# A change to a kernel

A Trainium2 kernel in raw Bass. Each change is traced through the code before it is run; then its result is given, and at the end why.

## The inputs

From the reference program:

~~~python
kernel_name = 'mk_dlrm_tower_d1_rec_r8_78c79f'
~~~

The reference program's inputs, by name, type and shape:

~~~text
dense_ctx: float32 [2048, 16]
ids: int32 [2048, 32]
tbl_0: float32 [1250, 64]
tbl_1: float32 [1250, 64]
tbl_2: float32 [125000, 64]
tbl_3: float32 [1250, 64]
tbl_4: float32 [1250, 64]
tbl_5: float32 [1250, 64]
tbl_6: float32 [1000, 64]
tbl_7: float32 [12500, 64]
tbl_8: float32 [1000, 64]
tbl_9: float32 [1000, 64]
tbl_10: float32 [1250, 64]
tbl_11: float32 [125000, 64]
tbl_12: float32 [125000, 64]
tbl_13: float32 [12500, 64]
tbl_14: float32 [12500, 64]
tbl_15: float32 [12500, 64]
tbl_16: float32 [12500, 64]
tbl_17: float32 [1000, 64]
tbl_18: float32 [1000, 64]
tbl_19: float32 [1250, 64]
tbl_20: float32 [1000, 64]
tbl_21: float32 [1250, 64]
tbl_22: float32 [1250, 64]
tbl_23: float32 [12500, 64]
tbl_24: float32 [1000, 64]
tbl_25: float32 [12500, 64]
tbl_26: float32 [1000, 64]
tbl_27: float32 [12500, 64]
tbl_28: float32 [1000, 64]
tbl_29: float32 [1000, 64]
tbl_30: float32 [1000, 64]
tbl_31: float32 [1000, 64]
W_top1: float32 [512, 512]
b_top1: float32 [512]
W_top2: float32 [512, 256]
b_top2: float32 [256]
W_top3: float32 [256, 1]
~~~

## The kernel

This version passes the check below. Parts that the changes do not touch are left out, as marked.

~~~python
from contextlib import ExitStack
import numpy as np
import concourse.bass as bass
from concourse import mybir
F32 = mybir.dt.float32
BF16 = mybir.dt.bfloat16
I32 = mybir.dt.int32
U32 = mybir.dt.uint32
ALU = mybir.AluOpType
ACT = mybir.ActivationFunctionType
AX = mybir.AxisListType
P = 128
BATCH = 2048
D = 64
TILES = BATCH // P
GROUPS = 4
GT = TILES // GROUPS
GB = GT * P
# ... lines 19 to 36 stand in the diff
PACKS_B = -(-(NSMALL - 2 * PACKS_A) // 2)
PACKS = PACKS_A + PACKS_B
NA, NB = 2 * PACKS_A, NSMALL - 2 * PACKS_A
SROWS = PACKS_A * QA + PACKS_B * QB
CA_COLS = NA * QA
SCOLS = CA_COLS + NB * QB
SCOLS_PAD = 2 * SROWS
# ... lines 44 to 51 stand in the diff
ONE = 3 * NSTREAM
assert FROWS <= FPAD
FEAT_BATCHES = [(0, GT), (GT, TILES - GT)]
FEAT_BANKS = [(0, 0, GT), (1, 0, GT), (0, GT, 6), (0, GT + 6, 6), (1, GT, 6), (1, GT + 6, 6)]
FEAT_NEEDS = [1, 2, 3, 3, 4, 4]
FEAT_BESIDE = {9: (2, 3), 12: (4, 5)}
DENSE = 16
H1, H2 = 512, 256
K1 = FIELDS * (FIELDS - 1) // 2 + DENSE
# ... lines 61 to 88 stand in the diff
    ctx = ExitStack()
    with ctx:
        def sb(name, shape, dt):
            return ctx.enter_context(nc.sbuf_tensor(name, shape, dt))
        def ps(name, shape, dt=F32):
# ... lines 94 to 117 stand in the diff
        rest = sb("rest", [P, SROWS], F32)
        parts = sb("parts", [P, 3, SCOLS_PAD], BF16)
        msums = sb("msums", [P, QM], F32)
# ... lines 121 to 136 stand in the diff
        prods = sb("prods", [P, TILES * QM], F32)
        prod = prods[:, 0:GT * SCOLS].rearrange("p (t c) -> p t c", t=GT)
        prodm = prods[:, :].rearrange("p (t q) -> p t q", t=TILES)
        s = sb("s", [P, TILES, FIELDS], F32)
        dense_sb = sb("dense_sb", [P, TILES, DENSE], F32)
        zT = sb("zT", [P, 2, KE, GB], F32)
        w1_sb = sb("w1_sb", [P, K1 // P, H1], F32)
        w2_sb = sb("w2_sb", [P, H1 // P, H2], F32)
        w3_sb = sb("w3_sb", [P, H2 // P], F32)
        b1_sb = sb("b1_sb", [P, MT1], F32)
        b2_sb = sb("b2_sb", [P, MT2], F32)
        y_sb = sb("y_sb", [P, TILES], F32)
        psD = ps("psD", [P, 3, 512])
        psL = ps("psL", [P, 2, 512])
        psZ = ps("psZ", [P, 1, 512])
        psH = ps("psH", [P, 2, 512])
        psY = psL[:, 0, 0:TILES]
        d_ids = sem("d_ids")
        d_q = sem("d_q")
# ... lines 156 to 167 stand in the diff
        chain = sem("chain")
        feat_ready = sem("feat_ready")
        featT_done = sem("featT_done")
        featT_copied = sem("featT_copied")
        dist_done = sem("dist_done")
        hot_done = sem("hot_done")
        small_summed = sem("small_summed")
        mid_summed = sem("mid_summed")
        parts_ready = sem("parts_ready")
# ... lines 177 to 183 stand in the diff
        zT_done = sem("zT_done")
        zT_copied = sem("zT_copied")
        h_done = sem("h_done")
        part_copied = sem("part_copied")
        h1_added = sem("h1_added")
        h1_ready = sem("h1_ready")
        h2_ready = sem("h2_ready")
        y_done = sem("y_done")
        y_copied = sem("y_copied")
        def z_bank(u, c):
            return psZ[:, 0, :] if u < GROUPS or c == 0 else psD[:, 0, :]
        block = ctx.enter_context(nc.Block())
        @block.sync
# ... lines 197 to 222 stand in the diff
            sp.wait_ge(d_out, 16)
        @block.gpsimd
        def _(pool):
            pool.memset(ident[:, :], 0.0).then_inc(ident_zero, 1)
            pool.memset(identb[:, :], 0.0).then_inc(ident_zero, 1)
            pool.wait_ge(ident_zero, 2)
            for m in (identb, ident):
# ... lines 230 to 255 stand in the diff
                act.activation((featAT, featBT)[which][:, t0 * P:(t0 + nt) * P],
                               psH[0:FPAD, i % 2, :].bitcast(BF16)[:, 0:nt * P], ACT.Copy).then_inc(featT_copied, 1)
            def indicator(dst, cols, tiles=None):
                nonlocal n
                act.wait_ge(dist_done, n + 1)
# ... lines 261 to 263 left out
                act.activation(dst, src, ACT.Relu, bias=1.0, scale=-1.0).then_inc(hot_done, 1)
                n += 1
            def small_hot(g, i):
# ... lines 267 to 280 stand in the diff
                    indicator(maskm[:, k % 2, (i - GROUPS) * GT:(i - GROUPS + 1) * GT, :], GT * QM, GT)
            def copy_zT(u, c):
                if u >= 2:
                    act.wait_ge(h_done, l1_done(u - 2))
                act.wait_ge(zT_done, u * KE + c + 1)
                act.activation(zT[:, u % 2, c, :], z_bank(u, c), ACT.Copy).then_inc(zT_copied, 1)
            def early_part(u):
                for m in range(MT1):
                    for k, i in mid_hots_beside(u, m):
                        mid_hot(k, i)
                    act.wait_ge(h_done, MT1 * u + m + 1)
                    act.activation(h1part[:, u, m, :], psH[:, (MT1 * u + m) % 2, :], ACT.Identity,
                                   bias=b1_sb[:, m:m + 1]).then_inc(part_copied, 1)
                    if u + 1 < GROUPS and m >= MT1 - KE:
                        copy_zT(u + 1, m - (MT1 - KE))
# ... lines 296 to 302 stand in the diff
                    small_hot(g, i)
            act.wait_ge(d_vec, 48)
            for c in range(KE):
# ... lines 306 to 311 stand in the diff
                for m in range(MT1):
                    act.wait_ge(h1_added, MT1 * g + m + 1)
                    act.activation(h1T[:, g % 2, m, :], h1T[:, g % 2, m, :], ACT.Relu).then_inc(h1_ready, 1)
                if g >= 1:
                    act.wait_ge(y_done, g)
                for m in range(MT2):
                    n_h = l1_done(GROUPS + g) + m
                    act.wait_ge(h_done, n_h + 1)
                    act.activation(h2T[:, m, :], psH[:, n_h % 2, :], ACT.Relu,
                                   bias=b2_sb[:, m:m + 1]).then_inc(h2_ready, 1)
                    if m == 0 and g + 1 < GROUPS:
                        for c in range(KE):
# ... lines 324 to 327 left out
        def _(dve):
            v = nc.vector
            done = [0]
            def link(ins):
                done[0] += 1
                ins.then_inc(chain, 1)
                dve.wait_ge(chain, done[0])
            for ft in (featA, featB):
                v.memset(ft[:, :, ONE:FPAD], 1.0)
            link(v.memset(parts[:, :, :], 0.0))
            dve.wait_ge(d_ids, 16)
            dve.wait_ge(d_q, 16)
            def features(ft, t0, nt):
                x, x1, x2 = (ft[:, t0:t0 + nt, i * NSTREAM:(i + 1) * NSTREAM] for i in range(3))
# ... lines 342 to 344 left out
                v.tensor_tensor(x2, sq, x1, ALU.subtract).then_inc(feat_ready, 1)
            for b, (t0, nt) in enumerate(FEAT_BATCHES):
                tt = slice(t0, t0 + nt)
# ... lines 348 to 350 left out
                link(v.scalar_tensor_tensor(out=tmp[0][:, tt, :], in0=raw, scalar=0.5, in1=rq_b, op0=ALU.add,
                                            op1=ALU.mult))
                link(v.tensor_scalar(tmp[1][:, tt, :], tmp[0][:, tt, :], -0.5, MAGIC, ALU.add, ALU.add))
                link(v.tensor_scalar_add(hi, tmp[1][:, tt, :], -MAGIC))
                features(featA, t0, nt)
                link(v.tensor_tensor(tmp[0][:, tt, :], hi, q_b, ALU.mult))
                link(v.tensor_tensor(featB[:, tt, 0:NSTREAM], raw, tmp[0][:, tt, :], ALU.subtract))
                features(featB, t0, nt)
            def halves(i, half):
                pp = slice(half * HALF, (half + 1) * HALF)
                na = 2 * QA * PACKS_A
                return (parts[pp, i, 0:na].rearrange("p (k h q) -> p k h q", h=2, q=QA)[:, :, half, :],
                        parts[pp, i, na:SCOLS_PAD].rearrange("p (k h q) -> p k h q", h=2, q=QB)[:, :, half, :])
            def small_rows(x, half):
                pp = slice(half * HALF, (half + 1) * HALF)
                na = QA * PACKS_A
                return (x[pp, 0:na].rearrange("p (k q) -> p k q", q=QA),
                        x[pp, na:SROWS].rearrange("p (k q) -> p k q", q=QB))
            def split_small():
                for i, src in ((0, sums), (1, rest)):
                    for half in (0, 1):
                        for ab in (0, 1):
                            last = v.tensor_copy(halves(i, half)[ab], small_rows(src, half)[ab])
                    link(last)
                    for half in (0, 1):
                        dst = small_rows(rest, half) if i == 0 else halves(2, half)
                        for ab in (0, 1):
                            last = v.tensor_tensor(dst[ab], small_rows(src, half)[ab], halves(i, half)[ab],
                                                   ALU.subtract)
                    if i == 0:
                        link(last)
# ... lines 382 to 463 stand in the diff
                n = l1_done(GROUPS + g) - MT1 + m
                dve.wait_ge(h_done, n + 1)
                if g == 0 and m == 0:
# ... lines 467 to 472 stand in the diff
                v.reduce_sum(sums[:, rr], small_sb[:, rr, :], axis=AX.X).then_inc(small_summed, 1)
            dve.wait_ge(small_summed, CHUNKS)
# ... lines 475 to 506 stand in the diff
        def _(pe):
            t_ = nc.tensor
            pe.wait_ge(ident_ready, 2)
            def feat_bank(i):
                which, t0, nt = FEAT_BANKS[i]
# ... lines 512 to 514 left out
                o = psH[0:FPAD, i % 2, :].bitcast(BF16)
                for t in range(nt):
                    last = t_.transpose(o[:, t * P:(t + 1) * P], (featA, featB)[which][:, t0 + t, :], identb[:, :])
                last.then_inc(featT_done, 1)
            nd = 0
            def dist_bank():
                nonlocal nd
                if nd >= 3:
                    pe.wait_ge(hot_done, nd - 2)
                nd += 1
                return psD[:, (nd - 1) % 3, :]
# ... lines 526 to 552 stand in the diff
                    c0, c1 = pack_span(k)
                    for i in range(3):
# ... lines 555 to 583 stand in the diff
                    last = t_.transpose(z_bank(u, c)[:, t * P:(t + 1) * P], z[:, t, c * P:(c + 1) * P], ident[:, :])
                last.then_inc(zT_done, 1)
            def h_bank_free(n):
# ... lines 587 to 589 left out
                if r < MT1 * GROUPS:
                    pe.wait_ge(part_copied, r + 1)
                    return
                g, i = divmod(r - MT1 * GROUPS, MT1 + MT2)
                if i < MT1:
                    pe.wait_ge(h1_added, g * MT1 + i + 1)
                else:
                    pe.wait_ge(h2_ready, g * MT2 + i - MT1 + 1)
            def layer1(u, m):
                n = l1_done(u) - MT1 + m
                h_bank_free(n)
                k0 = 0 if u < GROUPS else KE
                for c in range(KE):
                    pe.wait_ge(zT_copied, u * KE + c + 1)
                    last = t_.matmul(psH[:, n % 2, :], w1_sb[:, k0 + c, m * P:(m + 1) * P], zT[:, u % 2, c, :],
                                     start=(c == 0), stop=(c == KE - 1))
                last.then_inc(h_done, 1)
            def layer2(g, m):
                n = l1_done(GROUPS + g) + m
                h_bank_free(n)
                for c in range(MT1):
                    pe.wait_ge(h1_ready, MT1 * g + c + 1)
                    last = t_.matmul(psH[:, n % 2, :], w2_sb[:, c, m * P:(m + 1) * P], h1T[:, g % 2, c, :],
                                     start=(c == 0), stop=(c == MT1 - 1))
# ... lines 614 to 627 stand in the diff
            pe.wait_ge(featT_copied, 2)
            for i in range(NI):
                if i in FEAT_BESIDE:
                    for bank in FEAT_BESIDE[i]:
# ... lines 632 to 652 stand in the diff
            for g in range(GROUPS):
                for m in range(MT1):
                    for k, i in mid_hots_beside(g, m):
                        mid_dist(k, i)
                    layer1(g, m)
                    if g == 0 and m == 1:
                        for t in range(2, GT):
                            small_pick(2, t)
                    if g == 0 and m == 2:
                        for t in range(GT):
# ... lines 663 to 675 stand in the diff
                    layer1(GROUPS + g, m)
                    if m == 0 and g >= 1:
                        layer3(g - 1)
                layer2(g, 0)
                if g + 1 < GROUPS:
                    for c in range(KE):
                        transposes(GROUPS + g + 1, c)
                layer2(g, 1)
            layer3(GROUPS - 1)
def lookup_constants(bf16):
    q = np.array(Q, np.float32)
# ... lines 687 to 693 stand in the diff
                c[ONE, col] = 4.0
                continue
# ... lines 696 to 698 left out
            high = float(np.float32(k * k).astype(bf16))
# ... lines 700 to 703 left out
    for pack in range(PACKS):
        for half in (0, 1):
            f = 2 * pack + half
            f_hot += [f if f < NSMALL else None] * HALF
            k_hot += list(range(HALF))
    for m in range(NMID):
        f_hot += [NSMALL + m] * P
        k_hot += list(range(P))
    f_mask = [f for f in range(NSTREAM) for _ in range(Q[f])]
    k_mask = [k for f in range(NSTREAM) for k in range(Q[f])]
    return qconst, columns(f_hot, k_hot), columns(f_mask, k_mask)
def kernel(**inputs):
# ... lines 716 to 719 left out
    def arr(name):
        return np.asarray(inputs[name])
    def padded(f, parts, q):
        t = arr(f"tbl_{f}")
        full = np.zeros((parts * q, D), t.dtype)
        full[:t.shape[0]] = t
        return full.reshape(parts, q * D)
    qconst, hotc, maskc = lookup_constants(ml_dtypes.bfloat16)
    small = []
    for pack in range(PACKS):
        q = QA if pack < PACKS_A else QB
        pair = [padded(SMALL[f], HALF, q) if f < NSMALL else np.zeros((HALF, q * D), np.float32)
# ... lines 732 to 752 stand in the diff
    arrays["w2"] = arr("W_top2").reshape(MT1, P, H2).transpose(1, 0, 2)
    arrays["b2"] = arr("b_top2").reshape(MT2, P).T
    arrays["w3"] = arr("W_top3").reshape(MT2, P).T
    arrays = {k: np.ascontiguousarray(a) for k, a in arrays.items()}
    nc = _bacc.Bacc("TRN2", target_bir_lowering=False, num_devices=1)
    ap = {k: nc.dram_tensor(f"in_{k}", a.shape, _mybir.dt.from_np(a.dtype), kind="ExternalInput").ap()
# ... lines 759 to 765 stand in the diff
~~~

## The check

Each version is built for the chip and then run in the instruction-level simulator with its race detector on. The run must end, and the outputs must be finite and agree with the reference within bounds. A version can fail by a data race, a semaphore race, a deadlock, NaN or inf, wrong values, a read of memory that it has not written, or a refusal by the build. The simulator fills memory that was never written with NaN and refuses most reads of bytes that still belong to an earlier tile.

## Change 1, to the kernel above

~~~diff
--- before.py
+++ after.py
@@ -19,18 +19,15 @@
 ROWS = [1250, 1250, 125000, 1250, 1250, 1250, 1000, 12500, 1000, 1000, 1250, 125000, 125000, 12500, 12500,
         12500, 12500, 1000, 1000, 1250, 1000, 1250, 1250, 12500, 1000, 12500, 1000, 12500, 1000, 1000, 1000, 1000]
 FIELDS = len(ROWS)
-NMID = 3
 SMALL = sorted((f for f in range(FIELDS) if ROWS[f] < 2000), key=lambda f: -ROWS[f])
 MIDDLE = [f for f in range(FIELDS) if 2000 <= ROWS[f] < 20000]
 LARGE = [f for f in range(FIELDS) if ROWS[f] >= 20000]
-GATHERED = LARGE + MIDDLE[NMID:]
-NSMALL = len(SMALL)
+NSMALL, NBIG, NMID = len(SMALL), len(LARGE), len(MIDDLE)
 NSTREAM = NSMALL + NMID
-NFIRST = 2
-NLAST = len(GATHERED) - NFIRST
-ORDER = SMALL + GATHERED[:NFIRST] + MIDDLE[:NMID - 1] + GATHERED[NFIRST:] + [MIDDLE[NMID - 1]]
-MID0 = NSMALL + NFIRST
-LAST0 = MID0 + NMID - 1
+ORDER = SMALL + LARGE + MIDDLE
+BIG0 = NSMALL
+MID0 = NSMALL + NBIG
+assert (NSMALL, NBIG, NMID) == (21, 3, 8)
 HALF = P // 2
 QA, QB = 20, 16
 PACKS_A = -(-sum(ROWS[f] > HALF * QB for f in SMALL) // 2)
@@ -44,8 +41,11 @@
 CHUNKS = 4
 CROWS = SROWS // CHUNKS
 QM = -(-12500 // P)
-SLOT = QM * D
-assert SROWS == 2 * QM and SROWS % CHUNKS == 0 and QA * HALF >= 1250 and QB * HALF >= 1000
+DH = D // 2
+SLOT = QM * DH
+NSLOT = 4
+assert SROWS == 2 * QM and CROWS * D == SLOT and SLOT <= 2 * 2048
+assert QA * HALF >= 1250 and QB * HALF >= 1000
 Q = [QA] * NA + [QB] * NB + [QM] * NMID
 FROWS = 3 * NSTREAM + 2
 FPAD = 96
@@ -61,28 +61,45 @@
 EARLY = K1 // 2
 KE = EARLY // P
 MT1, MT2 = H1 // P, H2 // P
-EARLY_J = next(j for j in range(FIELDS) if DENSE + (j + 1) * j // 2 >= EARLY)
-assert EARLY_J == NSMALL + 1 and K1 == 512 and KE == 2 and NMID == 3
 MAGIC = 1.5 * 2.0 ** 23
-def pair_col(j):
-    return DENSE + j * (j - 1) // 2
+def early_columns():
+    c = [(i, 10 + j) for i in range(10) for j in range(10)]
+    for a in (0, 10):
+        c += [(a + i, a + 5 + j) for i in range(5) for j in range(5)]
+    for d in range(1, 5):
+        c += [(5 * b + i, 5 * b + i + d) for b in range(4) for i in range(5 - d)]
+    c += [(i, 20) for i in range(20)]
+    c += [(i, 21) for i in range(21)]
+    return c + [(i, 22) for i in range(9)]
+def late_columns():
+    c = [(i, 22) for i in range(9, 22)] + [(i, 23) for i in range(23)]
+    c += [(i, MID0 + m) for m in range(NMID - 1) for i in range(MID0)]
+    c += [(24 + i, 27 + j) for i in range(3) for j in range(3)]
+    for d in (1, 2):
+        c += [(24 + 3 * b + i, 24 + 3 * b + i + d) for b in range(2) for i in range(3 - d)]
+    c += [(i, 30) for i in range(24, 30)]
+    return c + [(i, 31) for i in range(31)]
+C_RECT, C_SQ, C_DIAG, C_20, C_21, C_22 = 16, 116, 166, 206, 226, 247
+L_23, L_MID, L_RECT, L_DIAG, L_30, L_31 = 13, 36, 204, 213, 219, 225
+assert len(early_columns()) + DENSE == EARLY and len(late_columns()) == K1 - EARLY
+assert len(set(early_columns() + late_columns())) == K1 - DENSE
 def pack_span(k):
     if k < PACKS_A:
         return 2 * QA * k, 2 * QA * (k + 1)
     a = CA_COLS + 2 * QB * (k - PACKS_A)
     return a, min(a + 2 * QB, SCOLS)
-HOT_ORDER = [("small", g) for g in range(GROUPS)] + [("mid", k) for k in range(NMID)]
-PICK_ORDER = [("small", g) for g in range(GROUPS)] + [("mid", k) for k in range(NMID)]
-def hot_before(item):
-    return sum((PACKS + GT) if kind == "small" else 2 * GROUPS for kind, _ in HOT_ORDER[:HOT_ORDER.index(item)])
-def hot_after(item):
-    return hot_before(item) + ((PACKS + GT) if item[0] == "small" else 2 * GROUPS)
-def picks_after(item):
-    return GROUPS * (PICK_ORDER.index(item) + 1)
+NI = PACKS + GT
+SMALL_HOTS = GROUPS * NI
+SMALL_PICKS = TILES
+AHEAD = 40
+def mid_hots(k):
+    return SMALL_HOTS + 2 * GROUPS * k
+def mid_picks(k):
+    return SMALL_PICKS + GROUPS * k
 def mid_hots_beside(g, m):
-    k = (0, 1, NMID, 2)[g]
-    return [(k, i) for i in (2 * m, 2 * m + 1)] if k < NMID else []
-MID_PICKS = {(2, 1): 0, (2, 2): 1, (3, 3): 2}
+    return [(g, 2 * m), (g, 2 * m + 1)]
+MID_PICKS = {(1, 3): 0, (2, 3): 1, (3, 3): 2}
+PICKED_EARLY = len(MID_PICKS)
 def l1_done(u):
     return MT1 * (u + 1) if u < GROUPS else MT1 * GROUPS + (MT1 + MT2) * (u - GROUPS) + MT1
 def dlrm_tower(nc, dense, ids, qconst, hotc, maskc, small, mids, big, w1, b1, w2, b2, w3, out):
@@ -94,24 +111,25 @@
             return ctx.enter_context(nc.psum_tensor(name, shape, dt))
         def sem(name):
             return ctx.enter_context(nc.semaphore(name))
-        slots = sb("slots", [P, 2, SLOT], F32)
-        lot = sb("lot", [P, 2 * SLOT], F32)
+        slots = sb("slots", [P, NSLOT, SLOT], F32)
+        lot = sb("lot", [P, CHUNKS * SLOT], F32)
         small_sb = lot[:, :].rearrange("p (r d) -> p r d", d=D)
         h1part = lot[:, 0:MT1 * BATCH].rearrange("p (u m b) -> p u m b", u=GROUPS, m=MT1)
         h1T = lot[:, MT1 * BATCH:MT1 * BATCH + 2 * MT1 * GB].rearrange("p (u m b) -> p u m b", u=2, m=MT1)
         n_ft = TILES * FPAD // 2
-        featA, featB = (slots[:, 1, i * n_ft:(i + 1) * n_ft].bitcast(BF16).rearrange(
+        featA, featB = (slots[:, NSLOT - 1, i * n_ft:(i + 1) * n_ft].bitcast(BF16).rearrange(
             "p (t f) -> p t f", t=TILES) for i in (0, 1))
         n_id = TILES * NSTREAM
-        tmp = [slots[:, 0, i * n_id:(i + 1) * n_id].rearrange("p (t f) -> p t f", t=TILES) for i in range(3)]
-        h2T = slots[:, 1, 0:MT2 * GB].rearrange("p (m b) -> p m b", m=MT2)
-        zL = slots[:, 1, MT2 * GB:MT2 * GB + GT * EARLY].rearrange("p (t k) -> p t k", t=GT)
+        tmp = [slots[:, NSLOT - 1, 2 * n_ft + i * n_id:2 * n_ft + (i + 1) * n_id].rearrange(
+            "p (t f) -> p t f", t=TILES) for i in range(3)]
+        assert 2 * n_ft + 3 * n_id <= SLOT
+        h2T = slots[:, 0, 0:MT2 * GB].rearrange("p (m b) -> p m b", m=MT2)
         ids_sb = sb("ids_sb", [P, TILES, FIELDS], I32)
         q_sb = sb("q_sb", [P, 2, NSTREAM], F32)
         featAT = sb("featAT", [FPAD, BATCH], BF16)
         featBT = sb("featBT", [FPAD, BATCH], BF16)
-        hotc_sb = sb("hotc_sb", [FROWS, (PACKS + NMID) * P], BF16)
-        maskc_sb = sb("maskc_sb", [FROWS, SCOLS + NMID * QM], BF16)
+        hotc_sb = sb("hotc_sb", [FPAD, (PACKS + NMID) * P], BF16)
+        maskc_sb = sb("maskc_sb", [FPAD, SCOLS + NMID * QM], BF16)
         ident = sb("ident", [P, P], F32)
         identb = sb("identb", [P, P], BF16)
         sums = sb("sums", [P, SROWS], F32)
@@ -121,16 +139,13 @@
         mparts = sb("mparts", [P, 2, 3, QM], BF16)
         n_hot = PACKS * GB // 2
         area = sb("area", [P, 2 * n_hot], F32)
-        hot_at = (0, n_hot, 2 * SLOT - 2 * n_hot, 2 * SLOT - n_hot)
+        hot_at = (0, n_hot, CHUNKS * SLOT - 2 * n_hot, CHUNKS * SLOT - n_hot)
         assert hot_at[2] >= (GROUPS - 1) * MT1 * GB
         hots = [(area, area, lot, lot)[g][:, hot_at[g]:hot_at[g] + n_hot].bitcast(BF16).rearrange(
             "p (k b) -> p k b", k=PACKS) for g in range(GROUPS)]
         zE = area[:, 0:TILES * EARLY].rearrange("p (t k) -> p t k", t=TILES)
-        n_row = GT * NLAST * D
-        rows_even = sb("rows_even", [P, GT * NLAST, D], F32)
-        rows_odd = area[:, TILES * EARLY:TILES * EARLY + n_row].rearrange("p (r d) -> p r d", d=D)
-        rows = [rows_even, rows_odd]
-        rows_first = sb("rows_first", [P, TILES * NFIRST, D], F32)
+        zL = area[:, TILES * EARLY:TILES * EARLY + GT * EARLY].rearrange("p (t k) -> p t k", t=GT)
+        rows = sb("rows", [P, NBIG, TILES, D], F32)
         hotm = sb("hotm", [P, 2, BATCH], BF16)
         masks = sb("masks", [P, 2, GT, SCOLS], BF16)
         maskm = sb("maskm", [P, 2, TILES, QM], BF16)
@@ -156,12 +171,12 @@
         d_const = sem("d_const")
         d_dense = sem("d_dense")
         d_small = [sem(f"d_small{c}") for c in range(CHUNKS)]
-        d_mid = [sem(f"d_mid{k}") for k in range(NMID)]
+        d_half = [sem(f"d_half{i}") for i in range(NSLOT)]
+        d_sum = [sem(f"d_sum{i}") for i in range(NSLOT)]
         d_w1 = sem("d_w1")
         d_w2 = sem("d_w2")
         d_vec = sem("d_vec")
-        d_first = [sem(f"d_first{h}") for h in (0, 1)]
-        d_rows = [sem(f"d_rows{g}") for g in range(GROUPS)]
+        d_big = [[sem(f"d_big{f}_{g}") for g in range(GROUPS)] for f in range(NBIG)]
         d_out = sem("d_out")
         ident_zero = sem("ident_zero")
         ident_ready = sem("ident_ready")
@@ -177,7 +192,6 @@
         mparts_ready = sem("mparts_ready")
         picked = sem("picked")
         taken = sem("taken")
-        rows_summed = sem("rows_summed")
         zE_ready = sem("zE_ready")
         zL_body = sem("zL_body")
         zL_ready = sem("zL_ready")
@@ -197,26 +211,22 @@
         def _(sp):
             sp.dma_start(ids_sb[:, :, :], ids).then_inc(d_ids, 16)
             sp.dma_start(q_sb[:, :, :], qconst).then_inc(d_q, 16)
-            sp.dma_start(hotc_sb[:, :], hotc).then_inc(d_const, 16)
-            sp.dma_start(maskc_sb[:, :], maskc).then_inc(d_const, 16)
             for c in range(CHUNKS):
-                n = CROWS * D
-                sp.dma_start(lot[:, c * n:(c + 1) * n], small[:, c * n:(c + 1) * n]).then_inc(d_small[c], 16)
-            sp.wait_ge(featT_done, len(FEAT_BANKS))
+                sp.dma_start(lot[:, c * SLOT:(c + 1) * SLOT],
+                             small[:, c * SLOT:(c + 1) * SLOT]).then_inc(d_small[c], 16)
             for k in range(NMID):
-                if k == 1:
-                    sp.wait_ge(d_first[0], 16 * TILES // 2 * NFIRST)
-                    sp.wait_ge(d_first[1], 16 * TILES // 2 * NFIRST)
-                if k >= 2:
-                    sp.wait_ge(mid_summed, k - 1)
-                sp.dma_start(slots[:, k % 2, :], mids[k]).then_inc(d_mid[k], 16)
+                if k == NSLOT - 1:
+                    sp.wait_ge(featT_done, len(FEAT_BANKS))
+                if k >= NSLOT:
+                    sp.wait_ge(mid_summed, k - NSLOT + 1)
+                sp.dma_start(slots[:, k % NSLOT, :], mids[k][:, 0, :]).then_inc(d_half[k % NSLOT], 16)
                 if k == 0:
                     sp.dma_start(dense_sb[:, :, :], dense).then_inc(d_dense, 16)
                     sp.dma_start(b1_sb[:, :], b1).then_inc(d_vec, 16)
                     sp.dma_start(b2_sb[:, :], b2).then_inc(d_vec, 16)
                     sp.dma_start(w3_sb[:, :], w3).then_inc(d_vec, 16)
                     sp.dma_start(w1_sb[:, :, :], w1).then_inc(d_w1, 16)
-                if k == 2:
+                if k == NSLOT:
                     sp.dma_start(w2_sb[:, :, :], w2).then_inc(d_w2, 16)
             sp.wait_ge(y_copied, 1)
             sp.dma_start(out, y_sb[:, :]).then_inc(d_out, 16)
@@ -230,26 +240,44 @@
                 pool.affine_select(out=m[:, :], in_=m[:, :], compare_op=ALU.not_equal, fill=1.0, base=0,
                                    pattern=[[-1, P]], channel_multiplier=1).then_inc(ident_ready, 1)
             pool.wait_ge(d_ids, 16)
-            def gather(dst, f, t, landed):
+            def gather(f, t):
                 pool.indirect_dma_start(
-                    out=dst, out_offset=None, in_=big[f],
+                    out=rows[:, f, t, :], out_offset=None, in_=big[f],
                     in_offset=bass.IndirectOffsetOnAxis(
                         ap=ids_sb[:, t, NSTREAM + f:NSTREAM + f + 1].bitcast(U32), axis=0),
-                ).then_inc(landed, 16)
+                ).then_inc(d_big[f][t // GT], 16)
+            def add_half_rows(k):
+                i = k % NSLOT
+                pool.wait_ge(d_half[i], 16 * (k // NSLOT + 1))
+                pool.dma_start(slots[:, i, :], mids[k][:, 1, :], accum_op=ALU.add,
+                               max_dma_last_dim=2 * SLOT).then_inc(d_sum[i], 16)
+            for f in (0, 1):
+                for t in range(TILES // 2):
+                    gather(f, t)
+            for t in range(TILES // 2, TILES // 2 + GT):
+                gather(0, t)
+            add_half_rows(0)
+            add_half_rows(1)
+            pool.wait_ge(picked, SMALL_PICKS)
+            add_half_rows(2)
+            for t in range(TILES // 2 + GT, TILES):
+                gather(0, t)
+            for t in range(TILES // 2, TILES):
+                gather(1, t)
+            add_half_rows(3)
             for t in range(TILES):
-                for f in range(NFIRST):
-                    gather(rows_first[:, t * NFIRST + f, :], f, t, d_first[t // (TILES // 2)])
-            for g in range(GROUPS):
-                if g == 1:
-                    pool.wait_ge(picked, picks_after(("small", 1)))
-                if g >= 2:
-                    pool.wait_ge(rows_summed, g - 1)
-                for t in range(GT):
-                    for f in range(NLAST):
-                        gather(rows[g % 2][:, t * NLAST + f, :], NFIRST + f, g * GT + t, d_rows[g])
+                gather(2, t)
+                if t == 5:
+                    add_half_rows(4)
+                if t == 11:
+                    add_half_rows(5)
+            for k in range(6, NMID):
+                add_half_rows(k)
         @block.scalar
         def _(act):
             n = 0
+            act.dma_start(hotc_sb[:, :], hotc).then_inc(d_const, 16)
+            act.dma_start(maskc_sb[:, :], maskc).then_inc(d_const, 16)
             def copy_feat(i):
                 which, t0, nt = FEAT_BANKS[i]
                 act.wait_ge(featT_done, i + 1)
@@ -267,14 +295,14 @@
                 if g == 2 and i == 0:
                     act.wait_ge(small_summed, CHUNKS)
                 if g >= 2 and i == PACKS:
-                    act.wait_ge(taken, picks_after(("small", g - 2)))
+                    act.wait_ge(taken, GT * (g - 1))
                 if i < PACKS:
                     indicator(hots[g][:, i, :], GB)
                 else:
                     indicator(masks[:, g % 2, i - PACKS, :], SCOLS)
             def mid_hot(k, i):
                 if k >= 2 and i == 0:
-                    act.wait_ge(taken, picks_after(("mid", k - 2)))
+                    act.wait_ge(taken, mid_picks(k - 1))
                 if i < GROUPS:
                     indicator(hotm[:, k % 2, i * GB:(i + 1) * GB], GB)
                 else:
@@ -296,7 +324,7 @@
             for i in (0, 1):
                 copy_feat(i)
             for g in range(GROUPS):
-                for i in range(PACKS + GT):
+                for i in range(NI):
                     if g == 0 and i in FEAT_BESIDE:
                         for bank in FEAT_BESIDE[i]:
                             copy_feat(bank)
@@ -306,6 +334,9 @@
                 copy_zT(0, c)
             for g in range(GROUPS):
                 early_part(g)
+            for k in range(GROUPS, NMID):
+                for i in range(2 * GROUPS):
+                    mid_hot(k, i)
             for c in range(KE):
                 copy_zT(GROUPS, c)
             for g in range(GROUPS):
@@ -382,82 +413,103 @@
                     else:
                         last.then_inc(parts_ready, 1)
             def small_take(g):
-                dve.wait_ge(hot_done, hot_after(("small", g)))
+                dve.wait_ge(hot_done, NI * (g + 1))
                 for t in range(GT):
-                    n = picks_after(("small", g)) - GT + t
+                    n = g * GT + t
                     dve.wait_ge(picked, n + 1)
                     v.tensor_tensor(prod[:, t, :], psL[:, n % 2, 0:SCOLS], masks[:, g % 2, t, :],
                                     ALU.mult).then_inc(taken, 1)
-                dve.wait_ge(taken, picks_after(("small", g)))
+                dve.wait_ge(taken, GT * (g + 1))
                 tt = slice(g * GT, (g + 1) * GT)
                 v.reduce_sum(s[:, tt, 0:NA], prod[:, :, 0:CA_COLS].rearrange("p t (f q) -> p t f q", q=QA),
                              axis=AX.X)
                 link(v.reduce_sum(s[:, tt, NA:NSMALL],
                                   prod[:, :, CA_COLS:SCOLS].rearrange("p t (f q) -> p t f q", q=QB), axis=AX.X))
             def mid_sums(k):
-                dve.wait_ge(d_mid[k], 16)
-                v.reduce_sum(msums[:, :], slots[:, k % 2, :].rearrange("p (r d) -> p r d", d=D),
+                ms = msums[:, :]
+                dve.wait_ge(d_sum[k % NSLOT], 16 * (k // NSLOT + 1))
+                v.reduce_sum(ms, slots[:, k % NSLOT, :].rearrange("p (r d) -> p r d", d=DH),
                              axis=AX.X).then_inc(mid_summed, 1)
                 dve.wait_ge(mid_summed, k + 1)
                 if k >= 2:
-                    dve.wait_ge(picked, picks_after(("mid", k - 2)))
+                    dve.wait_ge(picked, mid_picks(k - 1))
                 mrest = rest[:, 0:QM]
-                link(v.tensor_copy(mparts[:, k % 2, 0, :], msums[:, :]))
-                link(v.tensor_tensor(mrest, msums[:, :], mparts[:, k % 2, 0, :], ALU.subtract))
+                link(v.tensor_copy(mparts[:, k % 2, 0, :], ms))
+                link(v.tensor_tensor(mrest, ms, mparts[:, k % 2, 0, :], ALU.subtract))
                 link(v.tensor_copy(mparts[:, k % 2, 1, :], mrest))
                 v.tensor_tensor(mparts[:, k % 2, 2, :], mrest, mparts[:, k % 2, 1, :],
                                 ALU.subtract).then_inc(mparts_ready, 1)
+            def mid_product(k, g):
+                n = mid_picks(k) + g
+                tt = slice(g * GT, (g + 1) * GT)
+                dve.wait_ge(picked, n + 1)
+                v.tensor_tensor(prodm[:, tt, :], psL[:, n % 2, 0:GT * QM].rearrange("p (t q) -> p t q", t=GT),
+                                maskm[:, k % 2, tt, :], ALU.mult).then_inc(taken, 1)
             def mid_take(k):
-                dve.wait_ge(hot_done, hot_after(("mid", k)))
+                dve.wait_ge(hot_done, mid_hots(k + 1))
                 for g in range(GROUPS):
-                    n = picks_after(("mid", k)) - GROUPS + g
-                    dve.wait_ge(picked, n + 1)
+                    mid_product(k, g)
+                dve.wait_ge(taken, mid_picks(k + 1))
+                link(v.reduce_sum(s[:, :, MID0 + k:MID0 + k + 1], prodm, axis=AX.X))
+            def last_take():
+                k = NMID - 1
+                dve.wait_ge(hot_done, mid_hots(k + 1))
+                for g in range(GROUPS):
+                    mid_product(k, g)
+                    dve.wait_ge(taken, mid_picks(k) + g + 1)
                     tt = slice(g * GT, (g + 1) * GT)
-                    v.tensor_tensor(prodm[:, tt, :], psL[:, n % 2, 0:GT * QM].rearrange("p (t q) -> p t q", t=GT),
-                                    maskm[:, k % 2, tt, :], ALU.mult).then_inc(taken, 1)
-                    if k == NMID - 1:
-                        dve.wait_ge(taken, n + 1)
-                        link(v.reduce_sum(s[:, tt, FIELDS - 1:FIELDS], prodm[:, tt, :], axis=AX.X))
-                        if g == 0:
-                            late_pairs(0, FIELDS - 1, FIELDS, zL_ready)
-                if k < NMID - 1:
-                    dve.wait_ge(taken, picks_after(("mid", k)))
-                    link(v.reduce_sum(s[:, :, MID0 + k:MID0 + k + 1], prodm, axis=AX.X))
-            def first_rows(h):
-                n_t = TILES // 2
-                dve.wait_ge(d_first[h], 16 * n_t * NFIRST)
-                link(v.reduce_sum(s[:, h * n_t:(h + 1) * n_t, NSMALL:MID0],
-                                  rows_first[:, h * n_t * NFIRST:(h + 1) * n_t * NFIRST, :].rearrange(
-                                      "p (t f) d -> p t f d", t=n_t), axis=AX.X))
-            def last_rows(g):
-                dve.wait_ge(d_rows[g], 16 * GT * NLAST)
-                v.reduce_sum(s[:, g * GT:(g + 1) * GT, LAST0:FIELDS - 1],
-                             rows[g % 2][:, :, :].rearrange("p (t f) d -> p t f d", t=GT),
-                             axis=AX.X).then_inc(rows_summed, 1)
-                dve.wait_ge(rows_summed, g + 1)
-            def early_z(h):
-                n_t = TILES // 2
-                tt = slice(h * n_t, (h + 1) * n_t)
-                if h == 0:
-                    dve.wait_ge(d_dense, 16)
+                    link(v.reduce_sum(s[:, tt, FIELDS - 1:FIELDS], prodm[:, tt, :], axis=AX.X))
+                    if g == 0:
+                        late_last(0)
+            def big_rows(f, g0, g1):
+                for g in range(g0, g1):
+                    dve.wait_ge(d_big[f][g], 16 * GT)
+                tt = slice(g0 * GT, g1 * GT)
+                link(v.reduce_sum(s[:, tt, BIG0 + f:BIG0 + f + 1], rows[:, f, tt, :], axis=AX.X))
+            def outer(dst, tt, i0, ni, j0, nj):
+                nt = tt.stop - tt.start
+                return v.tensor_tensor(dst.rearrange("p t (i j) -> p t i j", j=nj),
+                                       s[:, tt, i0:i0 + ni].unsqueeze(3).to_broadcast([P, nt, ni, nj]),
+                                       s[:, tt, j0:j0 + nj].unsqueeze(2).to_broadcast([P, nt, ni, nj]), ALU.mult)
+            def by_one(dst, tt, i0, ni, j):
+                nt = tt.stop - tt.start
+                return v.tensor_tensor(dst, s[:, tt, i0:i0 + ni],
+                                       s[:, tt, j:j + 1].to_broadcast([P, nt, ni]), ALU.mult)
+            def diagonal(dst, tt, i0, nb, b, d):
+                x = s[:, tt, i0:i0 + nb * b].rearrange("p t (k i) -> p t k i", i=b)
+                return v.tensor_tensor(dst.rearrange("p t (k i) -> p t k i", i=b - d),
+                                       x[:, :, :, 0:b - d], x[:, :, :, d:b], ALU.mult)
+            def early_small(tt):
                 v.tensor_copy(zE[:, tt, 0:DENSE], dense_sb[:, tt, :])
-                for j in range(1, EARLY_J + 1):
-                    n_i = min(j, EARLY - pair_col(j))
-                    last = v.tensor_tensor(zE[:, tt, pair_col(j):pair_col(j) + n_i], s[:, tt, 0:n_i],
-                                           s[:, tt, j:j + 1].to_broadcast([P, n_t, n_i]), ALU.mult)
-                last.then_inc(zE_ready, 1)
-            def late_pairs(g, j0, j1, ready):
+                outer(zE[:, tt, C_RECT:C_SQ], tt, 0, 10, 10, 10)
+                outer(zE[:, tt, C_SQ:C_SQ + 25], tt, 0, 5, 5, 5)
+                outer(zE[:, tt, C_SQ + 25:C_DIAG], tt, 10, 5, 15, 5)
+                c = C_DIAG
+                for d in range(1, 5):
+                    diagonal(zE[:, tt, c:c + 4 * (5 - d)], tt, 0, 4, 5, d)
+                    c += 4 * (5 - d)
+                by_one(zE[:, tt, C_20:C_21], tt, 0, 20, 20)
+            def early_big(tt):
+                by_one(zE[:, tt, C_21:C_22], tt, 0, 21, 21)
+                by_one(zE[:, tt, C_22:EARLY], tt, 0, 9, 22).then_inc(zE_ready, 1)
+            def late_body(g):
                 tt = slice(g * GT, (g + 1) * GT)
-                for j in range(j0, j1):
-                    i0 = max(0, EARLY - pair_col(j))
-                    c = pair_col(j) + i0 - EARLY
-                    last = v.tensor_tensor(zL[:, :, c:c + j - i0], s[:, tt, i0:j],
-                                           s[:, tt, j:j + 1].to_broadcast([P, GT, j - i0]), ALU.mult)
-                last.then_inc(ready, 1)
+                by_one(zL[:, :, 0:L_23], tt, 9, 13, 22)
+                by_one(zL[:, :, L_23:L_MID], tt, 0, 23, 23)
+                v.tensor_tensor(zL[:, :, L_MID:L_RECT].rearrange("p t (j i) -> p t j i", i=MID0),
+                                s[:, tt, MID0:FIELDS - 1].unsqueeze(3).to_broadcast([P, GT, NMID - 1, MID0]),
+                                s[:, tt, 0:MID0].unsqueeze(2).to_broadcast([P, GT, NMID - 1, MID0]), ALU.mult)
+                outer(zL[:, :, L_RECT:L_DIAG], tt, 24, 3, 27, 3)
+                diagonal(zL[:, :, L_DIAG:L_DIAG + 4], tt, 24, 2, 3, 1)
+                diagonal(zL[:, :, L_DIAG + 4:L_30], tt, 24, 2, 3, 2)
+                by_one(zL[:, :, L_30:L_31], tt, 24, 6, 30).then_inc(zL_body, 1)
+            def late_last(g):
+                tt = slice(g * GT, (g + 1) * GT)
+                by_one(zL[:, :, L_31:EARLY], tt, 0, 31, 31).then_inc(zL_ready, 1)
             def late_z(g):
                 dve.wait_ge(zT_done, KE * (GROUPS + g))
-                late_pairs(g, EARLY_J, FIELDS - 1, zL_body)
-                late_pairs(g, FIELDS - 1, FIELDS, zL_ready)
+                late_body(g)
+                late_last(g)
             def add_half(g, m):
                 if g >= 2 and m == 0:
                     dve.wait_ge(h_done, l1_done(GROUPS + g - 2) + MT2)
@@ -467,6 +519,7 @@
                     dve.wait_ge(part_copied, MT1 * GROUPS)
                 v.tensor_tensor(h1T[:, g % 2, m, :], psH[:, n % 2, :], h1part[:, g, m, :],
                                 ALU.add).then_inc(h1_added, 1)
+            first, second = slice(0, TILES // 2), slice(TILES // 2, TILES)
             for c in range(CHUNKS):
                 dve.wait_ge(d_small[c], 16)
                 rr = slice(c * CROWS, (c + 1) * CROWS)
@@ -475,32 +528,34 @@
             split_small()
             small_take(0)
             small_take(1)
-            first_rows(0)
-            early_z(0)
-            mid_sums(0)
+            dve.wait_ge(d_dense, 16)
+            early_small(first)
+            big_rows(0, 0, 2)
+            big_rows(1, 0, 2)
+            early_big(first)
             small_take(2)
             small_take(3)
-            first_rows(1)
-            early_z(1)
-            last_rows(0)
+            early_small(second)
+            mid_sums(0)
+            big_rows(0, 2, 4)
+            big_rows(1, 2, 4)
+            early_big(second)
             mid_sums(1)
             mid_take(0)
-            mid_take(1)
-            late_pairs(0, EARLY_J, FIELDS - 1, zL_body)
             for k in range(2, NMID):
                 mid_sums(k)
-                mid_take(k)
+                mid_take(k - 1)
+                if k == NMID - 2:
+                    big_rows(2, 0, 4)
+            late_body(0)
+            last_take()
             for g in range(GROUPS):
                 if 1 <= g < GROUPS - 2:
                     late_z(g + 1)
                 for m in range(MT1):
                     add_half(g, m)
-                    if g == 0 and m == 0:
-                        last_rows(1)
                     if g == 0 and m == 1:
                         late_z(1)
-                if g + 2 < GROUPS:
-                    last_rows(g + 2)
                 if g == GROUPS - 2:
                     late_z(GROUPS - 1)
         @block.tensor
@@ -526,27 +581,27 @@
             def small_dist(g, i):
                 o = dist_bank()
                 if i < PACKS:
-                    t_.matmul(o, hotc_sb[:, i * P:(i + 1) * P], featAT[0:FROWS, g * GB:(g + 1) * GB],
+                    t_.matmul(o, hotc_sb[:, i * P:(i + 1) * P], featAT[:, g * GB:(g + 1) * GB],
                               start=True, stop=True).then_inc(dist_done, 1)
                 else:
                     c = (g * GT + i - PACKS) * P
-                    t_.matmul(o[:, 0:SCOLS], featBT[0:FROWS, c:c + P], maskc_sb[:, 0:SCOLS],
+                    t_.matmul(o[:, 0:SCOLS], featBT[:, c:c + P], maskc_sb[:, 0:SCOLS],
                               start=True, stop=True).then_inc(dist_done, 1)
             def mid_dist(k, i):
                 o = dist_bank()
                 if i < GROUPS:
                     t_.matmul(o, hotc_sb[:, (PACKS + k) * P:(PACKS + k + 1) * P],
-                              featAT[0:FROWS, i * GB:(i + 1) * GB], start=True, stop=True).then_inc(dist_done, 1)
+                              featAT[:, i * GB:(i + 1) * GB], start=True, stop=True).then_inc(dist_done, 1)
                 else:
                     for t in range(GT):
                         c = ((i - GROUPS) * GT + t) * P
-                        last = t_.matmul(o[:, t * QM:(t + 1) * QM], featBT[0:FROWS, c:c + P],
+                        last = t_.matmul(o[:, t * QM:(t + 1) * QM], featBT[:, c:c + P],
                                          maskc_sb[:, SCOLS + k * QM:SCOLS + (k + 1) * QM], start=True, stop=True)
                     last.then_inc(dist_done, 1)
             def small_pick(g, t):
                 if t == 0:
-                    pe.wait_ge(hot_done, hot_before(("small", g)) + PACKS)
-                n = picks_after(("small", g)) - GT + t
+                    pe.wait_ge(hot_done, NI * g + PACKS)
+                n = g * GT + t
                 if n >= 2:
                     pe.wait_ge(taken, n - 1)
                 for k in range(PACKS):
@@ -555,29 +610,29 @@
                         last = t_.matmul(psL[:, n % 2, c0:c1], hots[g][:, k, t * P:(t + 1) * P],
                                          parts[:, i, c0:c1], start=(i == 0), stop=(i == 2))
                 last.then_inc(picked, 1)
-            def mid_pick(k, g):
-                if g == 0:
-                    pe.wait_ge(hot_done, hot_before(("mid", k)) + GROUPS)
-                    pe.wait_ge(mparts_ready, k + 1)
-                n = picks_after(("mid", k)) - GROUPS + g
-                pe.wait_ge(taken, n - 1)
-                for t in range(GT):
-                    c = (g * GT + t) * P
-                    for i in range(3):
-                        last = t_.matmul(psL[:, n % 2, t * QM:(t + 1) * QM], hotm[:, k % 2, c:c + P],
-                                         mparts[:, k % 2, i, :], start=(i == 0), stop=(i == 2))
-                last.then_inc(picked, 1)
+            def mid_pick(k):
+                pe.wait_ge(hot_done, mid_hots(k) + GROUPS)
+                pe.wait_ge(mparts_ready, k + 1)
+                for g in range(GROUPS):
+                    n = mid_picks(k) + g
+                    pe.wait_ge(taken, n - 1)
+                    for t in range(GT):
+                        c = (g * GT + t) * P
+                        for i in range(3):
+                            last = t_.matmul(psL[:, n % 2, t * QM:(t + 1) * QM], hotm[:, k % 2, c:c + P],
+                                             mparts[:, k % 2, i, :], start=(i == 0), stop=(i == 2))
+                    last.then_inc(picked, 1)
             def transposes(u, c):
                 z = zE[:, u * GT:(u + 1) * GT, :] if u < GROUPS else zL
-                if u == 2 and c == 0:
-                    pe.wait_ge(zE_ready, 2)
+                if u < GROUPS and c == 0:
+                    pe.wait_ge(zE_ready, u // 2 + 1)
                 if u >= GROUPS:
                     pe.wait_ge(zL_body if c == 0 else zL_ready, u - GROUPS + 1)
                 n = u * KE + c
                 if u > GROUPS or (u == GROUPS and c == 0):
                     pe.wait_ge(zT_copied, n - 1 if u > GROUPS else n)
                 elif u == GROUPS:
-                    pe.wait_ge(hot_done, hot_after(HOT_ORDER[-1]))
+                    pe.wait_ge(hot_done, mid_hots(NMID))
                 elif n >= 1:
                     pe.wait_ge(zT_copied, n)
                 for t in range(GT):
@@ -614,14 +669,13 @@
                 last.then_inc(h_done, 1)
             def layer3(g):
                 if g == 0:
-                    pe.wait_ge(taken, picks_after(("mid", NMID - 1)))
+                    pe.wait_ge(taken, mid_picks(NMID))
                 pe.wait_ge(h2_ready, MT2 * (g + 1))
                 for t in range(GT):
                     for c in range(MT2):
                         last = t_.matmul(psY[:, g * GT + t:g * GT + t + 1], h2T[:, c, t * P:(t + 1) * P],
                                          w3_sb[:, c:c + 1], start=(c == 0), stop=(c == MT2 - 1))
                 last.then_inc(y_done, 1)
-            NI = PACKS + GT
             feat_bank(0)
             feat_bank(1)
             pe.wait_ge(d_const, 32)
@@ -632,21 +686,13 @@
                         feat_bank(bank)
                 small_dist(0, i)
             pe.wait_ge(featT_copied, len(FEAT_BANKS))
-            for i in range(NI):
-                small_dist(1, i)
-            for i in range(PACKS):
-                small_dist(2, i)
+            for n_d in range(NI, AHEAD):
+                small_dist(*divmod(n_d, NI))
             pe.wait_ge(parts_ready, 1)
-            for t in range(GT):
-                small_pick(0, t)
-            for t in range(GT):
-                small_pick(1, t)
-                small_dist(2, PACKS + t)
-            for i in range(NI):
-                small_dist(3, i)
-            small_pick(2, 0)
-            small_pick(2, 1)
-            pe.wait_ge(zE_ready, 1)
+            for n_p in range(2 * GT + 2):
+                small_pick(*divmod(n_p, GT))
+                for n_d in (AHEAD + 2 * n_p, AHEAD + 2 * n_p + 1):
+                    small_dist(*divmod(n_d, NI))
             pe.wait_ge(d_w1, 16)
             for c in range(KE):
                 transposes(0, c)
@@ -663,13 +709,16 @@
                             small_pick(3, t)
                     if g + 1 < GROUPS and m >= MT1 - KE:
                         transposes(g + 1, m - (MT1 - KE))
-                    if g == GROUPS - 1 and m == MT1 - 1:
-                        transposes(GROUPS, 0)
                     if (g, m) in MID_PICKS:
-                        for i in range(GROUPS):
-                            mid_pick(MID_PICKS[g, m], i)
+                        mid_pick(MID_PICKS[g, m])
+            for k in range(GROUPS, NMID):
+                for i in range(2 * GROUPS):
+                    mid_dist(k, i)
+                    if i == GROUPS - 1:
+                        mid_pick(k - 1)
+            mid_pick(NMID - 1)
             pe.wait_ge(d_w2, 16)
-            for c in range(1, KE):
+            for c in range(KE):
                 transposes(GROUPS, c)
             for g in range(GROUPS):
                 for m in range(MT1):
@@ -687,7 +736,7 @@
     qconst = np.ascontiguousarray(np.broadcast_to(np.stack([q, 1.0 / q])[None], (P, 2, NSTREAM)), np.float32)
     def columns(field_of, k_of):
         n = len(k_of)
-        c = np.zeros((FROWS, n), np.float32)
+        c = np.zeros((FPAD, n), np.float32)
         for col in range(n):
             f, k = field_of[col], k_of[col]
             if f is None:
@@ -732,21 +781,19 @@
                 for f in (2 * pack, 2 * pack + 1)]
         small.append(np.concatenate(pair))
     first = [i * (2 * FIELDS - 1 - i) // 2 for i in range(FIELDS)]
-    n_pairs = K1 - DENSE
-    rows = list(range(n_pairs, K1))
-    for j in range(1, FIELDS):
-        for i in range(j):
-            a, b = sorted((ORDER[i], ORDER[j]))
-            rows.append(first[a] + b - a - 1)
+    rows = list(range(K1 - DENSE, K1))
+    for i, j in early_columns() + late_columns():
+        a, b = sorted((ORDER[i], ORDER[j]))
+        rows.append(first[a] + b - a - 1)
     arrays = {
         "dense": arr("dense_ctx").reshape(P, TILES, DENSE),
-        "ids": arr("ids")[:, SMALL + MIDDLE[:NMID] + GATHERED].reshape(P, TILES, FIELDS),
+        "ids": arr("ids")[:, SMALL + MIDDLE + LARGE].reshape(P, TILES, FIELDS),
         "qconst": qconst, "hotc": hotc, "maskc": maskc,
         "small": np.concatenate(small, axis=1),
     }
     for k in range(NMID):
-        arrays[f"mid{k}"] = padded(MIDDLE[k], P, QM)
-    for n, f in enumerate(GATHERED):
+        arrays[f"mid{k}"] = padded(MIDDLE[k], P, QM).reshape(P, QM, 2, DH).transpose(0, 2, 1, 3).reshape(P, 2, SLOT)
+    for n, f in enumerate(LARGE):
         arrays[f"big{n}"] = arr(f"tbl_{f}")
     arrays["w1"] = arr("W_top1")[rows].reshape(K1 // P, P, H1).transpose(1, 0, 2)
     arrays["b1"] = arr("b_top1").reshape(MT1, P).T
@@ -759,7 +806,7 @@
           for k, a in arrays.items()}
     out = nc.dram_tensor("out_y", (P, TILES), _mybir.dt.float32, kind="ExternalOutput").ap()
     dlrm_tower(nc, ap["dense"], ap["ids"], ap["qconst"], ap["hotc"], ap["maskc"], ap["small"],
-               [ap[f"mid{k}"] for k in range(NMID)], [ap[f"big{n}"] for n in range(len(GATHERED))],
+               [ap[f"mid{k}"] for k in range(NMID)], [ap[f"big{n}"] for n in range(NBIG)],
                ap["w1"], ap["b1"], ap["w2"], ap["b2"], ap["w3"], out)
     r = _run(nc, [{f"in_{k}": a for k, a in arrays.items()}], core_ids=[0])
     return np.asarray(r.results[0]["out_y"]).reshape(BATCH, 1)
~~~

### Trace

**Step 1. Hunks in order, no judgement.**
- Constants: all 8 middle tables are streamed (NMID 3→8) and `ORDER` changes.
- `DH`, `SLOT = QM * DH` and `NSLOT = 4` redefine the slot geometry.
- `early_columns`/`late_columns`, `NI`, `AHEAD = 40`, `mid_hots`, `mid_picks` and `MID_PICKS` replace the order helpers.
- Buffers: `slots` is [P,4,SLOT]. feat and tmp move to slot 3, h2T to slot 0, zL into `area`. `rows` is [P,3,16,64]. hotc and maskc grow to FPAD rows.
- Semaphores: `d_half`, `d_sum` and `d_big` come in; `d_mid`, `d_first`, `d_rows` and `rows_summed` go.
- SP: loads first halves into four slots. Pool: gathers per (f,t) and accumulating DMAs. ACT: loads hotc and maskc, has new `taken` thresholds, and computes mid hots 4..7 after the early parts.
- DVE: new takes, pair products and body order. PE: K=96 operands, `mid_pick(k)`, and a new interleave of `small_dist` and `small_pick`.
- Host: FPAD rows, new weight row order, mids split into column halves.

**Step 2. Sizes.** ROWS has nine fields of 1250, twelve of 1000, eight of 12500 and three of 125000, so the assert (21, 3, 8) holds. PACKS_A = 5, PACKS_B = 6, PACKS = 11, NI = 15. SROWS = 100+96 = 196 = 2·98. SCOLS = 376. SLOT = 98·32 = 3136 = CROWS·D = 49·64. FROWS = 89 ≤ 96. Slot 3 needs 1536+1392 = 2928 ≤ 3136. zE and zL need 4096+1024 = 5120 ≤ 5632 of `area`.

**Step 3. SBUF total.** slots and lot take 50176 bytes each, area 22528, rows 12288, hotc 4864, maskc 2320. With the other printed tensors the sum is about 209480 bytes. The SBUF page gives about 208 KiB usable (212992), so it fits by roughly 3.5 KB, allocator rounding aside.

**Step 4. Are rows 89..95 of the K=96 operands written?** `v.memset(ft[:, :, ONE:FPAD], 1.0)` fills columns 87..95 of the features, the transposes carry all 96, and `np.zeros((FPAD, n))` puts zeros opposite them. Those products are 0, so this holds.

**Step 5. Slots.** Can SP overwrite features still in use? Slots 0..2 hold no tmp now; k = 3 waits `featT_done` 6, after every feature operation. For k = 4 the wait is `mid_summed` ≥ 1, after DVE read slot 0. Pool waits `d_half[i]` for 16 and then 32 before accumulating, which orders the accumulate after the plain load, and DVE waits `d_sum`. The order is closed. `max_dma_last_dim=2*SLOT` would split a row in two if it counts bytes; the Trainium skill does not say.

**Step 6. Gathers.** Each (f,t) has its own bytes in `rows`. `big_rows` waits 16·4 = 64 on `d_big[f][g]`, the full total of its four gathers, so no partial count is trusted. ids column NSTREAM+f matches the host's SMALL + MIDDLE + LARGE.

**Step 7. PE's opening interleave, run by hand.** `small_dist` takes a bank through `if nd >= 3: pe.wait_ge(hot_done, nd - 2)`. Distance nd therefore needs indicators 0..nd−3 finished. The first loops issue 0..14, and `range(NI, AHEAD)` issues 15..39. Distance 39 needs `hot_done` ≥ 37.

Which ACT indicators hold? `if g >= 2 and i == PACKS: act.wait_ge(taken, GT * (g - 1))`. For g = 2, i = 11 that is indicator 2·15+11 = 41, and it waits `taken` ≥ 4. The lower ones, 0..40, need only distances and, from 30 on, `small_summed`, which DVE supplies by itself. So `hot_done` reaches 41 with no pick at all, and stops there until four takes are done.

The loop is `for n_p in range(2 * GT + 2)`, with the pick first and then distances 40+2n_p and 41+2n_p:
- n_p = 0: pick 0 needs `hot_done` ≥ 11. Distances 40 and 41 need 38 and 39.
- n_p = 1: pick 1. Distances 42 and 43 need 40 and 41. Both can pass.
- n_p = 2: pick 2 needs `taken` ≥ 1. Distance 44 needs `hot_done` ≥ 42, so indicator 41 must be done.
- n_p = 3: pick 3 stands behind distance 44 in PE's own program.

**Step 8. Can anything else break that wait?** Indicator 41 needs `taken` ≥ 4. `taken` rises in `small_take` and `mid_product`; DVE is in `small_take(0)`, whose t = 3 waits `dve.wait_ge(picked, 4)`. `picked` is incremented only by PE's `small_pick` and `mid_pick`, and PE has issued picks 0, 1 and 2, so `picked` is 3 and `taken` is at most 3. `hot_done` is incremented only in `indicator`, which ACT runs in order. The cycle is: PE at distance 44 waits on ACT's indicator 41, ACT waits on DVE's fourth take, DVE waits on PE's fourth pick, and PE has not reached that pick. A wait holds back every later instruction of its engine, so no schedule escapes.

Is the index off by one? Distance 44 reuses bank 44 % 3 = 2, last filled by distance 41, whose reader is indicator 41. The count 42 is exactly that reader's completion. The earlier version issued distances only through 40 ahead of picks 0..3 and put distance 41 after pick 4, so it never met this edge. The omitted lines 261 to 263 sit inside `indicator`, after ACT's `taken` wait, and cannot lift it.

**Step 9. Later places, briefly.** For g = 3, indicator 56 needs `taken` ≥ 8. Distance 59 needs `hot_done` ≥ 57 and follows pick 9, so that edge alone would be fine. Pool's `picked` ≥ 16 stands after the gathers that `early_big(first)` needs and after `add_half_rows(0)`, so it makes no cycle of its own. `layer3(0)` waits `taken` 16+32 = 48, which matches the total. `early_columns` counts 100+50+40+20+21+9 = 240, and with 16 dense columns gives 256. `late_columns` counts 13+23+168+9+6+6+31 = 256. Column widths agree with the offsets.

**Step 10. Weighing.** The stall at distance 44 is reached on every schedule, before any output, and comes from printed lines alone. The accumulating DMA's split is the only other doubt and is weaker. The forecast is that PE, ACT and DVE will wait on each other for ever in the small-table phase, and the run will not end.

Verdict before the run: it deadlocks (chance of passing: 3 in 100).

### Result

The version deadlocked.

~~~text
DeadlockException: Deadlock detected!
simulate(): machine quiescent with 43 timeline(s) still parked — deadlock:
  core 0 I-1326: parked on SemWait { wait: SyncWait { sync_type: semaphore, id: 139, ant_name: Some("hot_done"), wait_mode: sem_ge_imm, wait_value: Some(42), wait_reg: None }, receive_overhead_ns: 29 }
  core 0 I-1345: parked on Device
~~~

## Trying a fix

Steps 7 and 8 found this: the first message line, `hot_done` with wait value 42, is PE's wait before distance 44, which `AHEAD = 40` places ahead of pick 3. A repair must keep distances 44 and later behind pick 3 and still issue all 60, in unchanged order.

~~~diff
--- before.py
+++ after.py
@@ -92,5 +92,5 @@
 SMALL_HOTS = GROUPS * NI
 SMALL_PICKS = TILES
-AHEAD = 40
+AHEAD = 38
 def mid_hots(k):
     return SMALL_HOTS + 2 * GROUPS * k
@@ -694,4 +694,6 @@
                 for n_d in (AHEAD + 2 * n_p, AHEAD + 2 * n_p + 1):
                     small_dist(*divmod(n_d, NI))
+            for n_d in range(AHEAD + 2 * (2 * GT + 2), SMALL_HOTS):
+                small_dist(*divmod(n_d, NI))
             pe.wait_ge(d_w1, 16)
             for c in range(KE):
~~~

Before pick 3, PE now issues distances through 43, needing `hot_done` 41, which indicators 0 to 40 supply. Pick 3 then frees indicator 41. The added loop issues 58 and 59, needing 56 and 57, after picks 0 to 7 permit the eighth take. The middle-table waits also close when counted on. The remaining risk is a race or a wrong value in the new layout or accumulating DMAs, which the stall hid; that weighs less than the closed counts. Chance of passing: 80 in 100.

The patched version passed the check.

The run confirms that the wait cycle is gone and that the later waits and values hold in the simulator; the patched version was not run on a chip. The patch cures the fault. It gives up two distances issued ahead of pick 0, and no other printed place needs mending. "A repair must keep distances 44 and later behind pick 3" is too strong: a third `masks` buffer could also free indicator 41.

## Why change 1 failed

The deciding rule comes from the printed waits: a semaphore wait must not stand, in its engine's own program, ahead of an instruction that it indirectly needs. Before the change, picks 0 to 3 stood ahead of distance 41, which protected these lines. A chip would hang too (not run); the Trainium skill's page on debugging hangs lists unsatisfiable semaphore waits as a cause.

The trace in hindsight. Steps 7 and 8 decided it, and their counts for the cycle recount correctly.

Step 7 has a false "only": indicators 0..40 "need only distances and, from 30 on, `small_summed`". In group 0, indicators 9 and 12 also stand behind `copy_feat(bank)`, which waits `featT_done`. PE supplies those transposes earlier, so the cycle is unchanged. Its phrase "with no pick at all" is false too: indicator 40 needs distance 40, which stands behind pick 0 in PE's program, so without a pick the count stops at 40. Picks 0 to 2 do pass, so the stall is the same.

Step 1 calls ACT's `taken` thresholds new, but only their spelling is: `GT * (g - 1)` equals the old `picks_after(("small", g - 2))`, and `mid_picks(k - 1)` equals the old `picks_after(("mid", k - 2))`.

Step 3's sum of 209480 bytes recounts, and the program reached simulation, so the space doubt is closed. Step 5's doubt about `max_dma_last_dim=2*SLOT` rested on unknown behaviour; that line is unchanged in the patched version, whose pass in the simulator settles nothing about the chip. Step 8's remark on omitted lines 261 to 263 carried no weight.

To carry over. When a change lets one engine issue work further ahead of the steps that free its buffers, number both sequences and check, for each bank-reuse wait, that every instruction of the waiting engine itself that the wait needs, through the other engines, stands earlier in that engine's own program.
